# Start-up loads regrouped: base weight fetched as two halves, small constant loads issued from GpSimd, PE warm-up and pre-gather work resized

A Trainium2 kernel in raw Bass, reviewed for correctness before it was run.

## The reference

~~~python
import numpy as np
import jax
import jax.numpy as jnp
def _softmax(x, axis=-1):
    return jax.nn.softmax(x, axis=axis)
def _gelu(x):
    return jax.nn.gelu(x, approximate=True)
def _silu(x):
    return jax.nn.silu(x)
def _sigmoid(x):
    return jax.nn.sigmoid(x)
def _layernorm(x, axis=-1, eps=1e-05):
    m = jnp.mean(x, axis=axis, keepdims=True)
    v = jnp.var(x, axis=axis, keepdims=True)
    return (x - m) / jnp.sqrt(v + eps)
def _scatter_add(tgt, idx, src, axis=0):
    return tgt.at[idx].add(src)
def _segment_sum(src, seg, n):
    return jax.ops.segment_sum(src, seg, n)
kernel_name = 'mk_adaln_ffn_d2_seqx_r8_348193'
def setup_inputs(seed: int=0):
    np.random.seed(seed)
    _w = jnp.asarray
    def _rec_inputs():
        import jax
        import jax.numpy as jnp
        _rk = jax.random.key(seed)
        x = 0.0001734 + 0.8201 * jax.random.normal(jax.random.fold_in(_rk, 1), (64, 32, 512), jnp.float32)
        _lenS = 32 - jax.random.randint(jax.random.fold_in(_rk, 7), (64,), 0, max(1, 32 // 4) + 1, jnp.int32)
        _lenS2 = 32 - jax.random.randint(jax.random.fold_in(_rk, 8), (64,), 0, max(1, 32 // 4) + 1, jnp.int32)
        itok_B_0_7 = jax.random.randint(jax.random.fold_in(_rk, 11), (64,), 0, 8, jnp.int32)
        itok_B_2182_4065 = jax.random.randint(jax.random.fold_in(_rk, 13), (64,), 2182, 4066, jnp.int32)
        return (x, itok_B_0_7, itok_B_2182_4065, _lenS)
    x, itok_B_0_7, itok_B_2182_4065, _lenS = _rec_inputs()
    def _L0_cond_setup():
        import jax, jax.numpy as jnp
        import numpy as np
        SESSION_CHANNELS = [128, 160, 192, 224, 240, 248, 252, 32]
        N_SESS = len(SESSION_CHANNELS)
        B, MAX_C, MAX_T = (16, 32, 512)
        HID, N_SRC = (64, 32)
        key = jax.random.key(seed)
        ks = jax.random.split(key, 7)
        session_ids = jax.random.randint(ks[0], (B,), 0, N_SESS)
        chan_table = jnp.asarray(SESSION_CHANNELS)
        channel_counts = chan_table[session_ids]
        seq_lens = jax.random.randint(ks[1], (B,), MAX_T // 2, MAX_T + 1)
        x = jax.random.normal(ks[2], (B, MAX_C, MAX_T), jnp.float32)
        cmask = (jnp.arange(MAX_C)[None, :] < channel_counts[:, None]).astype(x.dtype)
        tmask = (jnp.arange(MAX_T)[None, :] < seq_lens[:, None]).astype(x.dtype)
        x = x * cmask[:, :, None] * tmask[:, None, :]
        lim1 = 1.0 / np.sqrt(MAX_C)
        W_sess = jax.random.uniform(ks[3], (N_SESS, MAX_C, HID), jnp.float32, -lim1, lim1)
        b_sess = jax.random.uniform(ks[4], (N_SESS, HID), jnp.float32, -lim1, lim1)
        lim2 = 1.0 / np.sqrt(HID)
        W2 = jax.random.uniform(ks[5], (HID, N_SRC), jnp.float32, -lim2, lim2)
        b2 = jax.random.uniform(ks[6], (N_SRC,), jnp.float32, -lim2, lim2)
        return dict(x=x, session_ids=session_ids, channel_counts=channel_counts, seq_lens=seq_lens, W_sess=W_sess, b_sess=b_sess, W2=W2, b2=b2)
    _L0_cond_all = _L0_cond_setup()
    _L0_cond_in = {k: v for k, v in _L0_cond_all.items() if k in ('W_sess', 'b_sess', 'W2', 'b2')}
    del _L0_cond_all
    def _L0_ffn_setup():
        import jax, jax.numpy as jnp
        import numpy as np
        LORA_R = 16
        SCALE = 16.0 / np.sqrt(16.0)
        NUM_EXPERTS = 4
        TOP_K = 2
        IN_F = 512
        OUT_F = 512
        key = jax.random.key(seed)
        k_x, k_a, k_b, k_r = jax.random.split(key, 4)
        x = jax.random.normal(k_x, (2, 256, IN_F), dtype=jnp.float32)
        A = jax.random.normal(k_a, (NUM_EXPERTS, LORA_R, IN_F), dtype=jnp.float32) * (1.0 / np.sqrt(IN_F))
        B = jax.random.normal(k_b, (NUM_EXPERTS, OUT_F, LORA_R), dtype=jnp.float32) * 0.02
        Wr = jax.random.normal(k_r, (NUM_EXPERTS, IN_F), dtype=jnp.float32) * 0.02
        return {'x': x, 'A': A, 'B': B, 'Wr': Wr}
    _L0_ffn_all = _L0_ffn_setup()
    _L0_ffn_in = {k: v for k, v in _L0_ffn_all.items() if k in ('A', 'B', 'Wr')}
    del _L0_ffn_all
    def _L1_cond_setup():
        import jax, jax.numpy as jnp
        import numpy as np
        TOP_K = 2
        LANG_BIAS = 5.0
        SCALING = 32.0 / 16.0
        LANGUAGE_PAD_ID = -1
        key = jax.random.key(seed)
        ks = jax.random.split(key, 6)
        B, T, D, O, E, R = (4, 256, 512, 512, 8, 16)
        x = jax.random.normal(ks[0], (B, T, D), dtype=jnp.float32)
        language_ids = jax.random.randint(ks[1], (B,), 0, E).astype(jnp.int64)
        W = jax.random.normal(ks[2], (O, D), dtype=jnp.float32) * (1.0 / np.sqrt(D))
        Wr = jax.random.normal(ks[3], (E, D), dtype=jnp.float32) * (1.0 / np.sqrt(D))
        A = jax.random.normal(ks[4], (E, R, D), dtype=jnp.float32) * (1.0 / np.sqrt(D))
        Bm = jax.random.normal(ks[5], (O, R), dtype=jnp.float32) * 0.0
        Bm = jnp.broadcast_to(Bm, (E, O, R)) + jax.random.normal(ks[5], (E, O, R), dtype=jnp.float32) * 0.02
        return {'x': x, 'language_ids': language_ids, 'W': W, 'Wr': Wr, 'A': A, 'B': Bm}
    _L1_cond_all = _L1_cond_setup()
    _L1_cond_in = {k: v for k, v in _L1_cond_all.items() if k in ('W', 'Wr', 'A', 'B')}
    del _L1_cond_all
    def _L1_ffn_setup():
        import math
        import jax, jax.numpy as jnp
        import numpy as np
        SCALING = 16.0 / 32.0
        def real_fourier_orthogonal_multiply(c):
            n = c.shape[-1]
            sqrt_n = math.sqrt(n)
            pair_scale = math.sqrt(n / 2.0)
            max_f = (n - 1) // 2
            work = c.astype(jnp.float32)
            dc = (work[..., 0] * sqrt_n)[..., None].astype(jnp.complex64)
            cos = work[..., 1:1 + 2 * max_f:2] * pair_scale
            sin = work[..., 2:2 + 2 * max_f:2] * pair_scale
            mid = (cos - 1j * sin).astype(jnp.complex64)
            parts = [dc, mid]
            if n % 2 == 0:
                parts.append((work[..., -1] * sqrt_n)[..., None].astype(jnp.complex64))
            spectrum = jnp.concatenate(parts, axis=-1)
            return jnp.fft.irfft(spectrum, n=n, axis=-1).astype(c.dtype)
        key = jax.random.key(seed)
        ks = jax.random.split(key, 9)
        B, S, D_in, D_out, R0, R1, E = (4, 256, 512, 512, 32, 8, 3)
        x = jax.random.normal(ks[0], (B, S, D_in), dtype=jnp.float32)
        W_base = jax.random.normal(ks[1], (D_out, D_in), dtype=jnp.float32) * 0.02
        b_base = jax.random.normal(ks[2], (D_out,), dtype=jnp.float32) * 0.02
        enc0 = jax.random.normal(ks[3], (R0, D_in), dtype=jnp.float32) * 0.02
        enc1 = jax.random.normal(ks[4], (R1, D_in), dtype=jnp.float32) * 0.02
        coefs0 = jax.random.normal(ks[5], (E, D_out, R0), dtype=jnp.float32) * 0.02
        coefs1 = jax.random.normal(ks[6], (E, D_out, R1), dtype=jnp.float32) * 0.02
        mask0 = jax.random.randint(ks[7], (E, D_out, R0), 0, 2).astype(bool)
        mask1 = jax.random.randint(ks[8], (E, D_out, R1), 0, 2).astype(bool)
        return dict(x=x, W_base=W_base, b_base=b_base, enc0=enc0, enc1=enc1, coefs0=coefs0, coefs1=coefs1, mask0=mask0, mask1=mask1)
    _L1_ffn_all = _L1_ffn_setup()
    _L1_ffn_in = {k: v for k, v in _L1_ffn_all.items() if k in ('W_base', 'b_base', 'enc0', 'enc1', 'coefs0', 'coefs1', 'mask0', 'mask1')}
    del _L1_ffn_all
    return {'x': x, 'itok_B_0_7': itok_B_0_7, 'itok_B_2182_4065': itok_B_2182_4065, '_lenS': _lenS, 'L0_cond_W_sess': _L0_cond_in['W_sess'], 'L0_cond_b_sess': _L0_cond_in['b_sess'], 'L0_cond_W2': _L0_cond_in['W2'], 'L0_cond_b2': _L0_cond_in['b2'], 'L0_ffn_A': _L0_ffn_in['A'], 'L0_ffn_B': _L0_ffn_in['B'], 'L0_ffn_Wr': _L0_ffn_in['Wr'], 'L1_cond_W': _L1_cond_in['W'], 'L1_cond_Wr': _L1_cond_in['Wr'], 'L1_cond_A': _L1_cond_in['A'], 'L1_cond_B': _L1_cond_in['B'], 'L1_ffn_W_base': _L1_ffn_in['W_base'], 'L1_ffn_b_base': _L1_ffn_in['b_base'], 'L1_ffn_enc0': _L1_ffn_in['enc0'], 'L1_ffn_enc1': _L1_ffn_in['enc1'], 'L1_ffn_coefs0': _L1_ffn_in['coefs0'], 'L1_ffn_coefs1': _L1_ffn_in['coefs1'], 'L1_ffn_mask0': _L1_ffn_in['mask0'], 'L1_ffn_mask1': _L1_ffn_in['mask1']}
def reference(x, itok_B_0_7, itok_B_2182_4065, _lenS, L0_cond_W_sess, L0_cond_b_sess, L0_cond_W2, L0_cond_b2, L0_ffn_A, L0_ffn_B, L0_ffn_Wr, L1_cond_W, L1_cond_Wr, L1_cond_A, L1_cond_B, L1_ffn_W_base, L1_ffn_b_base, L1_ffn_enc0, L1_ffn_enc1, L1_ffn_coefs0, L1_ffn_coefs1, L1_ffn_mask0, L1_ffn_mask1):
    import jax
    import jax.numpy as jnp
    def _L0_cond_ref(x, session_ids, channel_counts, seq_lens, W_sess, b_sess, W2, b2):
        import jax, jax.numpy as jnp
        import numpy as np
        SESSION_CHANNELS = [128, 160, 192, 224, 240, 248, 252, 32]
        N_SESS = len(SESSION_CHANNELS)
        B, MAX_C, MAX_T = (16, 32, 512)
        HID, N_SRC = (64, 32)
        cmask = (jnp.arange(x.shape[1])[None, :] < channel_counts[:, None]).astype(x.dtype)
        xm = x * cmask[:, :, None]
        W = W_sess[session_ids]
        b = b_sess[session_ids]
        h = jnp.einsum('bct,bch->bht', xm, W) + b[:, :, None]
        h = jax.nn.gelu(h, approximate=False)
        out = jnp.einsum('bht,hs->bst', h, W2) + b2[None, :, None]
        tmask = (jnp.arange(x.shape[2])[None, :] < seq_lens[:, None]).astype(x.dtype)
        return out * tmask[:, None, :]
    def _L0_ffn_ref(x, A, B, Wr):
        import jax, jax.numpy as jnp
        import numpy as np
        LORA_R = 16
        SCALE = 16.0 / np.sqrt(16.0)
        NUM_EXPERTS = 4
        TOP_K = 2
        IN_F = 512
        OUT_F = 512
        orig_shape = x.shape
        flat = x.reshape(-1, orig_shape[-1])
        logits = flat @ Wr.T
        topk_vals, topk_idx = jax.lax.top_k(logits, TOP_K)
        T = flat.shape[0]
        neg_inf = jnp.finfo(logits.dtype).min
        sparse = jnp.full_like(logits, neg_inf)
        rows = jnp.arange(T)[:, None]
        sparse = sparse.at[rows, topk_idx].set(topk_vals)
        gates = jax.nn.softmax(sparse, axis=-1)
        mid = jnp.einsum('tf,erf->ter', flat, A)
        all_deltas = jnp.einsum('ter,eor->teo', mid, B) * SCALE
        delta = jnp.sum(gates[:, :, None] * all_deltas, axis=1)
        return delta.reshape(*orig_shape[:-1], -1)
    def _L1_cond_ref(x, language_ids, W, Wr, A, B):
        import jax, jax.numpy as jnp
        import numpy as np
        TOP_K = 2
        LANG_BIAS = 5.0
        SCALING = 32.0 / 16.0
        LANGUAGE_PAD_ID = -1
        base = jnp.einsum('btd,od->bto', x, W)
        E = Wr.shape[0]
        logits = jnp.einsum('btd,ed->bte', x.astype(jnp.float32), Wr.astype(jnp.float32))
        expert_targets = language_ids
        valid = expert_targets >= 0
        tgt = jnp.where(valid, expert_targets, 0)
        bias = jax.nn.one_hot(tgt, E, dtype=logits.dtype) * LANG_BIAS
        bias = jnp.where(valid[:, None], bias, 0.0)
        logits = logits + bias[:, None, :]
        topw, topi = jax.lax.top_k(logits, TOP_K)
        weights = jax.nn.softmax(topw, axis=-1)
        gates = jnp.sum(jax.nn.one_hot(topi, E, dtype=weights.dtype) * weights[..., None], axis=-2)
        gates = gates.astype(x.dtype)
        h = jnp.einsum('btd,erd->bter', x, A)
        lora_out = jnp.einsum('bter,bte,eor->bto', h, gates, B)
        return base + SCALING * lora_out
    def _L1_ffn_ref(x, W_base, b_base, enc0, enc1, coefs0, coefs1, mask0, mask1):
        import math
        import jax, jax.numpy as jnp
        import numpy as np
        SCALING = 16.0 / 32.0
        def real_fourier_orthogonal_multiply(c):
            n = c.shape[-1]
            sqrt_n = math.sqrt(n)
            pair_scale = math.sqrt(n / 2.0)
            max_f = (n - 1) // 2
            work = c.astype(jnp.float32)
            dc = (work[..., 0] * sqrt_n)[..., None].astype(jnp.complex64)
            cos = work[..., 1:1 + 2 * max_f:2] * pair_scale
            sin = work[..., 2:2 + 2 * max_f:2] * pair_scale
            mid = (cos - 1j * sin).astype(jnp.complex64)
            parts = [dc, mid]
            if n % 2 == 0:
                parts.append((work[..., -1] * sqrt_n)[..., None].astype(jnp.complex64))
            spectrum = jnp.concatenate(parts, axis=-1)
            return jnp.fft.irfft(spectrum, n=n, axis=-1).astype(c.dtype)
        base = jnp.einsum('bsd,od->bso', x, W_base) + b_base
        e0 = jnp.einsum('bsd,rd->bsr', x, enc0)
        e1 = jnp.einsum('bsd,rd->bsr', x, enc1)
        w0 = coefs0 * mask0.astype(coefs0.dtype)
        w1 = coefs1 * mask1.astype(coefs1.dtype)
        decoded = jnp.einsum('bsr,eor->ebso', e0, w0) + jnp.einsum('bsr,eor->ebso', e1, w1)
        transformed = real_fourier_orthogonal_multiply(decoded)
        update = transformed.sum(axis=0)
        return base + update * SCALING
    x = x + _L0_ffn_ref(_L0_cond_ref(x, itok_B_0_7, _lenS, itok_B_2182_4065, L0_cond_W_sess, L0_cond_b_sess, L0_cond_W2, L0_cond_b2), L0_ffn_A, L0_ffn_B, L0_ffn_Wr)
    x = x + _L1_ffn_ref(_L1_cond_ref(x, itok_B_0_7, L1_cond_W, L1_cond_Wr, L1_cond_A, L1_cond_B), L1_ffn_W_base, L1_ffn_b_base, L1_ffn_enc0, L1_ffn_enc1, L1_ffn_coefs0, L1_ffn_coefs1, L1_ffn_mask0, L1_ffn_mask1)
    return x
_drawn_inputs = setup_inputs
def setup_inputs(seed=0):
    import zlib
    import numpy as np
    out = dict(_drawn_inputs(seed))
    spreads = {}
    factors = {'L0_cond_b_sess': 3.636, 'L1_cond_Wr': 8.0, 'L1_ffn_enc1': 3.871, 'L1_ffn_coefs1': 4.098}
    for name, (base, spread) in spreads.items():
        noise = np.random.default_rng([zlib.crc32(name.encode()), seed]).standard_normal(out[name].shape)
        drawn = base * np.exp(spread * noise) if base else spread * noise
        out[name] = jnp.asarray(drawn.astype(out[name].dtype))
    for name, factor in factors.items():
        out[name] = (out[name] * factor).astype(out[name].dtype)
    return out
~~~

## The kernel before

This version passed the check below.

Parts that the change does not touch are left out, as marked.

~~~python
from contextlib import ExitStack
import numpy as np
import concourse.bass as bass
from concourse import mybir
class Tile:
    def __init__(self, n, c, ring, total):
        self.n, self.c, self.ring, self.total = n, c, ring, total
        self.slot = c % ring
    def __add__(self, d):
        return Tile(self.n, self.c + d, self.ring, self.total)
    def __sub__(self, d):
        return self + (-d)
    @property
    def real(self):
        return self.n is not None or 0 <= self.c < self.total
    @property
    def last(self):
        return self.n is None and self.c == self.total - 1
    @property
    def past(self):
        return self.n is None and self.c == self.total
    def count(self, per_tile=1, more=0):
        if self.n is None:
            return per_tile * self.c + more
        return self.n * (per_tile * self.ring) + (per_tile * self.c + more)
    def round(self, per_round, more=0):
        if self.n is None:
            return per_round * (self.c // self.ring) + more
        return self.n * per_round + (per_round * (self.c // self.ring) + more)
    def after(self, d):
        return self.n is not None or self.c >= d
def run_tiles(eng, ring, total, first, last, body, head=None):
    head = head or 2 * ring - 1
    rounds = (total - 2 - head) // ring
    stop = head + rounds * ring
    for c in range(first, head):
        body(Tile(None, c, ring, total))
    with eng.Fori(0, rounds) as n:
        for c in range(head, head + ring):
            body(Tile(n, c, ring, total))
    for c in range(stop, last + 1):
        body(Tile(None, c, ring, total))
def adaln_ffn(nc, x, session_ids, seq_lens, channel_counts, W_sess, b_sess, W2, b2, A0, B0, Wr0,
              W, Wr1, A1, B1, W_base, b_base, enc0, enc1, coefs0, coefs1, mask0, mask1, dft, out):
    fp32, f32r = mybir.dt.float32, mybir.dt.float32r
    i32, u8 = mybir.dt.int32, mybir.dt.uint8
    ALU = mybir.AluOpType
    ACT = mybir.ActivationFunctionType
    X = mybir.AxisListType.X
    ds = bass.ds
    NB, C, T = x.shape
    S, _, H = W_sess.shape
    P = 128
    QB = P // C
    NT = NB // QB
    NC = T // P
    E0, R = A0.shape[0], A0.shape[1]
    E1 = A1.shape[0]
    D = T
    K0, K1 = E0 * R, E1 * R
    NM = K0 + E0
    R0, R1 = enc0.shape[0], enc1.shape[0]
    RE = R0 + R1
    NE = coefs0.shape[0]
    L1C = K1 + E1
    NX = L1C + D
    OA = D // 2
    half_x = (slice(0, L1C + OA), slice(L1C + OA, NX))
    NX0, NX1 = L1C + OA, D - OA
    LANG_BIAS, SCALE0, SCALE1, NEG = 5.0, 4.0, 2.0, -3.0e38
    WARM_UP, KEEP_UP = 6, 4
    HP = P // 2
    x_groups = x.rearrange("(g j b) c t -> (b c) g j t", j=2, b=QB // 2)
    x_tiles = x.rearrange("(g b) c t -> (b c) g t", b=QB)
    out_tiles = out.rearrange("(g b) c t -> (b c) g t", b=QB)
    ctx = ExitStack()
    with ctx:
        def sb(name, shape, dt=fp32):
            return ctx.enter_context(nc.sbuf_tensor(name, shape, dt))
        def sem(name):
            return ctx.enter_context(nc.semaphore(name))
        bank = [ctx.enter_context(nc.psum_tensor(f"bank{k}", [P, 512], fp32)) for k in range(8)]
        ident = sb("ident", [P, P])
        delta = sb("delta", [P, C])
        quad = sb("quad", [P, QB])
        p_col = sb("p_col", [P, 1])
        t_col = sb("t_col", [P, NC])
        pair = sb("pair", [P, QB // 2])
        quad_no = sb("quad_no", [P, 1])
        quad_tmp = sb("quad_tmp", [P, 2])
        in_quad = sb("in_quad", [P, 1])
        rev0 = sb("rev0", [P, E0])
        rev1 = sb("rev1", [P, E1])
        lane1 = sb("lane1", [P, E1])
        table = sb("table", [P, 2])
        id_b = sb("id_b", [P, NB], i32)
        cc_b = sb("cc_b", [P, NB], i32)
        sl_b = sb("sl_b", [P, NB], i32)
        id_tok = sb("id_tok", [P, NT])
        t_mask = sb("t_mask", [P, NC, NB])
        id_eq = sb("id_eq", [P, 2, NB])
        id_sel = sb("id_sel", [P, 2, NB])
        select = sb("select", [P, 2 * NB, C], f32r)
        one_hot = sb("one_hot", [S, NB])
        w_sess = sb("w_sess", [P, 2, H])
        w_sess2 = sb("w_sess2", [P, 2, 2, H], f32r)
        b_sess2 = sb("b_sess2", [S, 2, H])
        w_up = sb("w_up", [P, 2, NT, H])
        w_low = sb("w_low", [P, NT, H])
        h_bias = sb("h_bias", [P, NB // 2])
        w2_blk = sb("w2_blk", [P, 2 * C])
        b2_b = sb("b2_b", [P, C])
        routers = sb("routers", [NM + E1, D])
        routersT = sb("routersT", [P, NC, NM + E1])
        w_nat = sb("w_nat", [P, NC, D])
        wbase_nat = sb("wbase_nat", [P, NC, D])
        dft_sb = sb("dft_sb", [P, NC, D])
        enc = sb("enc", [P, D])
        coef = [sb(f"coef{a}", [P, NE, NC * n]) for a, n in enumerate((R0, R1))]
        mask = [sb(f"mask{a}", [P, NE, NC * n], u8) for a, n in enumerate((R0, R1))]
        wsum = sb("wsum", [P, NC, P])
        w_h, w_l = (select[:, k * NB:(k + 1) * NB, :].rearrange("p b c -> p (b c)").rearrange("p (k n) -> p k n", k=NC)
                    for k in range(2))
        wb_h = sb("wb_h", [P, NC, D], f32r)
        wb_l = sb("wb_l", [P, NC, D], f32r)
        a1_nat = sb("a1_nat", [P, D])
        b1_t = sb("b1_t", [P, E1 * NC, R])
        b0_t = sb("b0_t", [P, E0 * NC, R])
        b0_h = sb("b0_h", [P, NC, 2, K0], f32r)
        b0_l = sb("b0_l", [P, NC, 2, K0], f32r)
        b1_h = sb("b1_h", [P, NC, K1], f32r)
        b1_l = sb("b1_l", [P, NC, K1], f32r)
        mxh = sb("mxh", [P, NC, NX], f32r)
        mxl = sb("mxl", [P, NC, NX], f32r)
        enc_up, enc_low, g_parts = (mxl[:, k, 0:D] for k in range(3))
        bmh = sb("bmh", [P, NX], f32r)
        bml = sb("bml", [P, NX], f32r)
        m2h = sb("m2h", [P, D], f32r)
        m2l = sb("m2l", [P, D], f32r)
        bias_b = sb("bias_b", [P, D])
        xn = sb("xn", [P, 3, 2, T])
        xg = [sb(f"xg{k}", [P, 2, T], f32r) for k in range(3)]
        wg_up = [sb(f"wg_up{k}", [P, 2, QB // 2, H], f32r) for k in range(3)]
        wg_low = [sb(f"wg_low{k}", [P, QB // 2, H], f32r) for k in range(3)]
        hact = sb("hact", [P, 3, 2, T])
        ysum = sb("ysum", [P, 3, NC, QB, C])
        y0 = sb("y0", [P, 3, NC, QB, C])
        mid = sb("mid", [P, NT, NM])
        r0 = [sb(f"r0_{k}", [P, NT, E0]) for k in range(7)]
        s0 = [sb(f"s0_{k}", [P, NT]) for k in range(8)]
        gates0 = sb("gates0", [P, NT, E0])
        lang = sb("lang", [P, NT, E1])
        xs = dft_sb
        xth, xtl = ([buf[:, part, :].rearrange("p (k n) -> p k n", k=NC) for buf in xg] for part in range(2))
        gm = sb("gm", [P, 3, 2, K0])
        gmt = [buf[:, :, :].rearrange("p b h -> p (b h)") for buf in wg_low]
        gh = sb("gh", [P, 3, K1])
        ght_h, ght_l = ([buf[:, part, :, :].rearrange("p b h -> p (b h)") for buf in wg_up] for part in range(2))
        r1 = [sb(f"r1_{k}", [P, E1]) for k in range(7)]
        s1 = [sb(f"s1_{k}", [P, 1]) for k in range(9)]
        o_sb = wbase_nat
        ids_in, lens_in, sess_in, bsess_in, w2_in, b2_in = map(sem, ("ids_in", "lens_in", "sess_in", "bsess_in", "w2_in", "b2_in"))
        routers_in, coef_in, dft_in, enc_in = map(sem, ("routers_in", "coef_in", "dft_in", "enc_in"))
        w_in, a1_in, b1_in, b0_in, bias_in = map(sem, ("w_in", "a1_in", "b1_in", "b0_in", "bias_in"))
        wbase_in = [sem(f"wbase_in{k}") for k in range(NC)]
        table_used = sem("table_used")
        zeroed, consts, ident_ready = sem("zeroed"), sem("consts"), sem("ident_ready")
        prep, bias_hot = sem("prep"), sem("bias_hot")
        select_first, select_last = sem("select_first"), sem("select_last")
        id_sel_ready = sem("id_sel_ready")
        first_doubled, rest_doubled, pair_ready = sem("first_doubled"), sem("rest_doubled"), sem("pair_ready")
        wsel_done, small_done = sem("wsel_done"), sem("small_done")
        wsess_split, wsel_saved, hbias_saved = sem("wsess_split"), sem("wsel_saved"), sem("hbias_saved")
        routersT_saved, wsum_step = sem("routersT_saved"), sem("wsum_step")
        w_h_ready, w_split, b1_split = sem("w_h_ready"), sem("w_split"), sem("b1_split")
        b0_split = [sem(f"b0_split{k}") for k in range(2)]
        wbh_saved = sem("wbh_saved")
        x1_in = [sem(f"x1_in{k}") for k in range(3)]
        xh_ready, xl_ready, wb_ready = sem("xh_ready"), sem("xl_ready"), sem("wb_ready")
        a_done, h_ready = sem("a_done"), sem("h_ready")
        y_done, ysum_ready, y0_ready = sem("y_done"), sem("ysum_ready"), sem("y0_ready")
        mid_done, mid_saved = sem("mid_done"), sem("mid_saved")
        g_done, g_up_saved, g_low_saved, wb_done, wb_saved = map(sem, ("g_done", "g_up_saved", "g_low_saved", "wb_done", "wb_saved"))
        enc_up_ready, enc_low_ready = sem("enc_up_ready"), sem("enc_low_ready")
        a1t_done, a1h_ready, a1l_ready, wr1_split = sem("a1t_done"), sem("a1h_ready"), sem("a1l_ready"), sem("wr1_split")
        m1_done, mx_ready, mxh_ready, mxl_ready = sem("m1_done"), sem("mx_ready"), sem("mxh_ready"), sem("mxl_ready")
        m2_done, m2h_ready, m2l_ready = sem("m2_done"), sem("m2h_ready"), sem("m2l_ready")
        bm_done, bmh_ready, bml_ready = sem("bm_done"), sem("bmh_ready"), sem("bml_ready")
        route0, gap0_ready, exp0_ready, gates0_ready = sem("route0"), sem("gap0_ready"), sem("exp0_ready"), sem("gates0_ready")
        x2_in = [sem(f"x2_in{k}") for k in range(3)]
        xt_done, xth_ready, xtl_ready = sem("xt_done"), sem("xth_ready"), sem("xtl_ready")
        gm_ready, gmt_done, gmth_ready, gmtl_ready = sem("gm_ready"), sem("gmt_done"), sem("gmth_ready"), sem("gmtl_ready")
        l1_done, x_done, route1, gap1_ready, exp1_ready = sem("l1_done"), sem("x_done"), sem("route1"), sem("gap1_ready"), sem("exp1_ready")
        gh_ready, ght_done, ghth_ready, ghtl_ready = sem("gh_ready"), sem("ght_done"), sem("ghth_ready"), sem("ghtl_ready")
        out_done, out_saved, half_saved, gate1 = sem("out_done"), sem("out_saved"), sem("half_saved"), sem("gate1")
        stored = [sem(f"stored{k}") for k in range(3)]
        bank_a, bank_y, bank_mid = bank[0:2], (bank[2], bank[3], bank[5]), bank[4]
        slots = [(bank[0], bank[1]), (bank[2], bank[3]), (bank[4], bank[5])]
        bank_g, bank_x = bank[6], bank[7]
        bank_bm = bank[5], bank[3]
        bank_wb = bank[4:8]
        bank_small, bank_g_t, bank_a1 = bank[2], bank[3], bank[5]
        psum_hbias = bank_small[:, 0:NB]
        psum_routers = bank_small[:, NB:NB + NC * (NM + E1)].rearrange("p (k n) -> p k n", k=NC)
        def select_part(engine, k):
            n = NB // 2
            return engine.tensor_tensor(
                select[:, k * n:(k + 1) * n, :],
                id_sel[:, :, :].rearrange("p j b -> p (j b)")[:, k * n:(k + 1) * n].unsqueeze(2).to_broadcast([P, n, C]),
                delta[:, :].unsqueeze(1).to_broadcast([P, n, C]), ALU.mult)
        block = ctx.enter_context(nc.Block())
        @block.sync
        def _(sp):
            def load(t):
                if not t.real:
                    return
                if t.after(3):
                    sp.wait_ge(xl_ready, t.count(2, -4))
                for half in range(2):
                    sp.dma_start(xn[half * HP:(half + 1) * HP, t.slot, :, :],
                                 x_groups[:, ds(t.count(), 1), :, :].squeeze(1)).then_inc(x1_in[t.slot], 16)
            def double_w(first, last, doubled):
                for j in range(2):
                    here, there = slice(j * HP, (j + 1) * HP), slice((1 - j) * HP, (2 - j) * HP)
                    sp.dma_start(w_up[there, j, first:last, :], w_up[here, j, first:last, :]).then_inc(doubled, 16)
            sp.dma_start(id_b[:, :], session_ids.partition_broadcast(P)).then_inc(ids_in, 16)
            sp.dma_start(cc_b[:, :], channel_counts.partition_broadcast(P)).then_inc(ids_in, 16)
            sp.dma_start(w_sess[:, :, :], W_sess.rearrange("(j s) c h -> (s c) j h", j=2)).then_inc(sess_in, 16)
            for k in range(NC):
                sp.dma_start(wbase_nat[:, k, :], W_base[k * P:(k + 1) * P, :]).then_inc(wbase_in[k], 16)
            sp.dma_start(b_sess2[:, :, :], b_sess.unsqueeze(1).to_broadcast([S, 2, H])).then_inc(bsess_in, 16)
            sp.dma_start(routers[0:K0, :], A0.rearrange("e r t -> (e r) t")).then_inc(routers_in, 16)
            sp.dma_start(routers[K0:NM, :], Wr0).then_inc(routers_in, 16)
            sp.dma_start(routers[NM:NM + E1, :], Wr1).then_inc(routers_in, 16)
            sp.dma_start(sl_b[:, :], seq_lens.partition_broadcast(P)).then_inc(lens_in, 16)
            sp.dma_start(b2_b[:, :], b2.partition_broadcast(P)).then_inc(b2_in, 16)
            sp.wait_ge(zeroed, 8 + QB)
            sp.dma_start(w2_blk[0:H, 0:C], W2).then_inc(w2_in, 16)
            sp.dma_start(w2_blk[H:2 * H, C:2 * C], W2).then_inc(w2_in, 16)
            for half in range(2):
                sp.dma_start(enc[half * HP:half * HP + R0, :], enc0).then_inc(enc_in, 16)
                sp.dma_start(enc[half * HP + R0:half * HP + RE, :], enc1).then_inc(enc_in, 16)
            load(Tile(None, 0, 3, NT))
            sp.wait_ge(wsel_saved, 3)
            double_w(0, 4, first_doubled)
            load(Tile(None, 1, 3, NT))
            load(Tile(None, 2, 3, NT))
            sp.wait_ge(wsel_saved, 12)
            double_w(4, NT, rest_doubled)
            load(Tile(None, 3, 3, NT))
            load(Tile(None, 4, 3, NT))
            sp.dma_start(a1_nat[:, :], A1.rearrange("e r d -> (e r) d")).then_inc(a1_in, 16)
            for k in range(2):
                sp.dma_start(w_nat[:, k * NC // 2:(k + 1) * NC // 2, :],
                             W.rearrange("(k p) n -> p k n", p=P)[:, k * NC // 2:(k + 1) * NC // 2, :]).then_inc(w_in, 16)
                load(Tile(None, 5 + k, 3, NT))
            sp.dma_start(b1_t[:, :, :], B1.rearrange("e (k p) r -> p (e k) r", p=P)).then_inc(b1_in, 16)
            load(Tile(None, 7, 3, NT))
            sp.dma_start(b0_t[:, :, :], B0.rearrange("e (k p) r -> p (e k) r", p=P)).then_inc(b0_in, 16)
            sp.dma_start(bias_b[:, :], b_base.partition_broadcast(P)).then_inc(bias_in, 16)
            run_tiles(sp, 3, NT, 8, NT - 1, load, head=8)
            sp.wait_ge(g_done, 1)
            def load2(t):
                if not t.real:
                    return
                if t.after(3):
                    sp.wait_ge(xt_done, t.count(1, -2))
                sp.dma_start(xs[:, t.slot, :], x_tiles[:, ds(t.count(), 1), :].squeeze(1)).then_inc(x2_in[t.slot], 16)
            def store(t):
                if not t.real:
                    return
                sp.wait_ge(half_saved, t.count(1, 1))
                if t.n is None and t.c == NT - 1:
                    sp.dma_start(out_tiles[:, t.c, 0:OA], o_sb[:, t.slot, 0:OA]).then_inc(stored[t.slot], 16)
                    sp.wait_ge(out_saved, NT)
                    sp.dma_start(out_tiles[:, t.c, OA:D], o_sb[:, t.slot, OA:D]).then_inc(stored[t.slot], 16)
                    return
                sp.wait_ge(out_saved, t.count(1, 1))
                sp.dma_start(out_tiles[:, ds(t.count(), 1), :].squeeze(1), o_sb[:, t.slot, :]).then_inc(stored[t.slot], 16)
            def step(t):
                load2(t + 2)
                store(t - 2)
            run_tiles(sp, 3, NT, -2, NT + 1, step)
            for k in range(3):
                sp.wait_ge(stored[k], 16 * (len(range(k, NT, 3)) + (k == (NT - 1) % 3)))
        @block.gpsimd
        def _(pool):
            g = nc.gpsimd
            g.memset(ident[:, :], 0.0).then_inc(zeroed, 1)
            g.memset(delta[:, :], 0.0).then_inc(zeroed, 1)
            g.memset(quad[:, :], 1.0).then_inc(zeroed, 1)
            g.iota(p_col[:, :], pattern=[[0, 1]], base=0, channel_multiplier=1,
                   allow_small_or_imprecise_dtypes=True).then_inc(consts, 1)
            g.iota(t_col[:, :], pattern=[[P, NC]], base=0, channel_multiplier=1,
                   allow_small_or_imprecise_dtypes=True).then_inc(consts, 1)
            g.iota(rev0[:, :], pattern=[[-1, E0]], base=E0, channel_multiplier=0,
                   allow_small_or_imprecise_dtypes=True).then_inc(consts, 1)
            g.iota(rev1[:, :], pattern=[[-1, E1]], base=E1, channel_multiplier=0,
                   allow_small_or_imprecise_dtypes=True).then_inc(consts, 1)
            g.iota(lane1[:, :], pattern=[[1, E1]], base=0, channel_multiplier=0,
                   allow_small_or_imprecise_dtypes=True).then_inc(consts, 1)
            pool.wait_ge(zeroed, 3)
            for q in range(QB):
                g.affine_select(out=delta[:, :], in_=delta[:, :], compare_op=ALU.not_equal, fill=1.0,
                                base=-C * q, pattern=[[-1, C]], channel_multiplier=1).then_inc(zeroed, 1)
                pool.wait_ge(zeroed, 4 + q)
            g.affine_select(out=quad[:, :], in_=quad[:, :], compare_op=ALU.is_ge, fill=0.0,
                            base=0, pattern=[[-C, QB]], channel_multiplier=1).then_inc(zeroed, 1)
            pool.wait_ge(zeroed, 4 + QB)
            g.affine_select(out=quad[:, :], in_=quad[:, :], compare_op=ALU.is_ge, fill=0.0,
                            base=C - 1, pattern=[[C, QB]], channel_multiplier=-1).then_inc(zeroed, 1)
            g.affine_select(out=ident[:, :], in_=ident[:, :], compare_op=ALU.not_equal, fill=1.0,
                            base=0, pattern=[[-1, P]], channel_multiplier=1).then_inc(ident_ready, 1)
            g.memset(w2_blk[:, :], 0.0).then_inc(zeroed, 1)
            g.memset(enc[:, :], 0.0).then_inc(zeroed, 1)
            g.memset(wsum[:, :, :], 0.0).then_inc(zeroed, 1)
            pool.wait_ge(id_sel_ready, 2)
            select_part(g, 3).then_inc(select_last, 1)
            def spread_w(t):
                if not t.real:
                    return
                if t.after(3):
                    pool.wait_ge(a_done, t.count(2, -4))
                if t.n is None and t.c == 0:
                    pool.wait_ge(pair_ready, 1)
                    pool.wait_ge(wsel_saved, 3)
                    pool.wait_ge(first_doubled, 32)
                if t.n is None and t.c == 4:
                    pool.wait_ge(wsel_saved, 12)
                    pool.wait_ge(rest_doubled, 32)
                up = [P, 2, QB // 2, H]
                g.tensor_tensor(wg_up[t.slot][:, :, :, :], w_up[:, :, ds(t.count(), 1), :].to_broadcast(up),
                                pair[:, :].unsqueeze(1).unsqueeze(3).to_broadcast(up), ALU.mult).then_inc(wb_ready, 1)
                low = [P, QB // 2, H]
                g.tensor_tensor(wg_low[t.slot][:, :, :], w_low[:, ds(t.count(), 1), :].to_broadcast(low),
                                pair[:, :].unsqueeze(2).to_broadcast(low), ALU.mult).then_inc(wb_ready, 1)
            def mask_y(t):
                if not t.real:
                    return
                pool.wait_ge(ysum_ready, t.count(1, 1))
                if t.after(3):
                    pool.wait_ge(mid_done, t.count(1, -2))
                g.tensor_tensor(y0[:, t.slot, :, :, :], ysum[:, t.slot, :, :, :],
                                t_mask[:, :, ds(t.count(QB), QB)].unsqueeze(3).to_broadcast([P, NC, QB, C]),
                                ALU.mult).then_inc(y0_ready, 1)
            def step(t):
                spread_w(t + 1)
                mask_y(t - 1)
            run_tiles(pool, 3, NT, -1, NT + 1, step)
            def gate_l0(t):
                if not t.real:
                    return
                if t.after(3):
                    pool.wait_ge(gmt_done, t.count(1, -2))
                shape = [P, 2, E0, R]
                g.tensor_tensor(gm[:, t.slot, :, :].rearrange("p a (e r) -> p a e r", e=E0),
                                mid[:, ds(t.count(), 1), 0:K0].rearrange("p a (e r) -> p a e r", e=E0).to_broadcast(shape),
                                gates0[:, ds(t.count(), 1), :].unsqueeze(3).to_broadcast(shape),
                                ALU.mult).then_inc(gm_ready, 1)
            pool.wait_ge(gates0_ready, 1)
            run_tiles(pool, 3, NT, -2, NT + 1, lambda t: gate_l0(t + 2))
        @block.scalar
        def _(act):
            a = nc.scalar
            act.wait_ge(consts, 5)
            a.activation(table[:, 0:1], p_col[:, :], ACT.Gelu).then_inc(table_used, 1)
# ... lines 367 to 387 left out
            def save_wsel(k):
# ... lines 389 to 391 left out
                for j in range(2):
                    half = slice(j * HP, (j + 1) * HP)
                    a.activation(w_up[half, j, four, :], gathered[half, :, 0, :], ACT.Copy).then_inc(wsel_saved, 1)
                a.activation(w_low[:, four, :], gathered[:, :, 1, :], ACT.Copy).then_inc(wsel_saved, 1)
            save_wsel(0)
            save_wsel(1)
            save_wsel(2)
            save_wsel(3)
            act.wait_ge(enc_in, 64)
            a.activation(enc_up, enc[:, :], ACT.Copy).then_inc(enc_up_ready, 1)
            act.wait_ge(small_done, 1)
            for k in range(2):
# ... lines 404 to 465 left out
        def _(dve):
# ... lines 467 to 485 left out
            dve.wait_ge(id_sel_ready, 2)
            dve.wait_ge(zeroed, 5 + QB)
            select_part(v, 0).then_inc(select_first, 1)
            v.tensor_tensor(pair[:, :], quad[:, 0:QB // 2], quad[:, QB // 2:QB], ALU.add).then_inc(pair_ready, 1)
# ... lines 490 to 497 left out
            def step(t):
                u = t + 1
                if u.real:
                    dve.wait_ge(xh_ready, u.count(1, 1))
                    for j in range(2):
                        low = slice((1 - j) * HP, (2 - j) * HP)
                        v.tensor_tensor(xg[u.slot][low, j, :], xn[low, u.slot, j, :], xg[u.slot][low, j, :].bitcast(fp32),
                                        ALU.subtract).then_inc(xl_ready, 1)
                u = t - 1
                if u.real:
# ... lines 508 to 510 left out
                    v.tensor_tensor(ysum[:, u.slot, :, :, :].rearrange("p k b c -> p (k b) c"),
                                    bank_y[u.slot][:, :].rearrange("p (n c) -> p n c", c=C),
                                    b2_b[:, :].unsqueeze(1).to_broadcast([P, NC * QB, C]), ALU.add).then_inc(ysum_ready, 1)
                u = t - 2
                if u.real:
# ... lines 516 to 520 left out
            dve.wait_ge(wsum_step, 2)
            dve.wait_ge(zeroed, 8 + QB)
            parts = [(wsum[:, :, cols], [coef[a][:, e, :].rearrange("p (k r) -> p k r", k=NC) for e in range(NE)])
                     for a, cols in enumerate((slice(0, R0), slice(R0, RE)))]
            for dst, terms in parts:
                v.tensor_tensor(dst, terms[0], terms[1], ALU.add).then_inc(wsum_step, 1)
# ... lines 527 to 530 left out
            dve.wait_ge(wsum_step, 2 * NE)
            v.tensor_copy(wsum[:, :, HP:HP + RE], wsum[:, :, 0:RE]).then_inc(wsum_step, 1)
            dve.wait_ge(enc_up_ready, 1)
            v.tensor_tensor(enc_low[0:HP, :], enc[0:HP, :], enc_up[0:HP, :].bitcast(fp32), ALU.subtract).then_inc(enc_low_ready, 1)
            dve.wait_ge(hbias_saved, 2)
            v.tensor_copy(routersT[:, :, :], psum_routers).then_inc(routersT_saved, 1)
            dve.wait_ge(lens_in, 16)
            for k in range(NC):
                v.tensor_scalar(t_mask[:, k, :], sl_b[:, :], t_col[:, k:k + 1], None, ALU.is_gt).then_inc(prep, 1)
            dve.wait_ge(b2_in, 16)
            step(Tile(None, -1, 3, NT))
            dve.wait_ge(g_up_saved, 1)
            v.tensor_tensor(g_parts[HP:P, :], bank_g_t[HP:P, :], g_parts[HP:P, :].bitcast(fp32), ALU.subtract).then_inc(g_low_saved, 1)
            step(Tile(None, 0, 3, NT))
            step(Tile(None, 1, 3, NT))
# ... lines 546 to 683 left out
                    output(old, 1)
                if t.real:
                    dve.wait_ge(l1_done, t.count(1, 1))
                    v.tensor_tensor(l, slots[t.slot][0][:, K1:L1C], lang[:, ds(t.count(), 1), :].squeeze(1),
                                    ALU.add).then_inc(route1, 1)
                chained(t, 1)
                if t.real:
                    v.tensor_reduce(top, l, X, ALU.max).then_inc(route1, 1)
                chained(t, 2)
                if t.real:
                    v.scalar_tensor_tensor(w, l, top, rev1[:, :], ALU.is_equal, ALU.mult).then_inc(route1, 1)
                chained(t, 3)
                if t.real:
                    v.tensor_reduce(best, w, X, ALU.max).then_inc(route1, 1)
                chained(t, 4)
                if t.real:
                    v.tensor_scalar(hot1, w, best, None, ALU.is_equal).then_inc(route1, 1)
                chained(t, 5)
                if t.real:
                    v.scalar_tensor_tensor(l2, hot1, NEG, l, ALU.mult, ALU.add).then_inc(route1, 1)
                if u.real:
                    dve.wait_ge(ghth_ready, u.count(1, 1))
                    v.tensor_tensor(ght_l[u.slot][:, :], bank_g[:, 0:P], ght_h[u.slot][:, :].bitcast(fp32),
                                    ALU.subtract).then_inc(ghtl_ready, 1)
                if t.past:
                    output(old, 1)
            step2(Tile(None, -1, 3, NT))
            for k in range(2):
                dve.wait_ge(bmh_ready, k + 1)
                v.tensor_tensor(bml[:, half_x[k]], bank_bm[k][:, 0:(NX0, NX1)[k]],
                                bmh[:, half_x[k]].bitcast(fp32), ALU.subtract).then_inc(bml_ready, 1)
            run_tiles(dve, 3, NT, 0, NT + 1, step2)
        @block.tensor
        def _(pe):
            mm = nc.tensor.matmul
            def gather(first, last):
                for t in range(first, last):
                    for j in range(2):
                        done = mm(bank[t // 4][:, (t % 4) * 2 * H:(t % 4 + 1) * 2 * H],
                                  select[:, j * NB + t * QB:j * NB + (t + 1) * QB, :].rearrange("p b c -> p (b c)"),
                                  w_sess2[:, j, :, :].rearrange("p a h -> p (a h)"), start=(j == 0), stop=(j == 1))
                    if t % 4 == 3:
                        done.then_inc(wsel_done, 1)
            pe.wait_ge(ident_ready, 1)
            for _ in range(WARM_UP):
                mm(bank[7][:, 0:P], ident[:, :], ident[:, :], start=True, stop=True)
            def turn_wbase(k):
                pe.wait_ge(wbase_in[k], 16)
                for m in range(NC):
                    mm(bank_wb[m][:, k * P:(k + 1) * P], wbase_nat[:, k, m * P:(m + 1) * P], ident[:, :],
                       start=(k == 0), stop=False)
            BEFORE = 3
            for k in range(BEFORE):
                turn_wbase(k)
            pe.wait_ge(wsess_split, 2)
            pe.wait_ge(select_first, 2)
            gather(0, NT // 2)
            pe.wait_ge(select_last, 2)
            gather(NT // 2, NT)
            for k in range(BEFORE, NC):
                turn_wbase(k)
            pe.wait_ge(bsess_in, 16)
            pe.wait_ge(bias_hot, 1)
            pe.wait_ge(wsel_saved, 9)
            mm(psum_hbias, b_sess2[:, :, :].rearrange("s a h -> s (a h)"), one_hot[:, :], start=True, stop=True)
            pe.wait_ge(routers_in, 48)
            n = NM + E1
            for k in range(NC):
                last = nc.tensor.transpose(psum_routers[:, k, :], routers[:, k * P:(k + 1) * P], ident[0:n, 0:n])
            last.then_inc(small_done, 1)
            pe.wait_ge(dft_in, 16)
            pe.wait_ge(wsum_step, 2 * NE + 1)
            pe.wait_ge(wsel_saved, 12)
            for k in range(NC):
                last = mm(bank_g_t[:, :], wsum[:, k, :], dft_sb[:, k, :], start=(k == 0), stop=(k == NC - 1))
            last.then_inc(g_done, 1)
            def step(t):
                u = t
                if u.real:
                    pe.wait_ge(xl_ready, u.count(2, 2))
                    pe.wait_ge(wb_ready, u.count(2, 2))
                    for j in range(2):
                        up = slice(j * HP, (j + 1) * HP)
                        if u.after(1):
                            pe.wait_ge(h_ready, u.count(2, j - 1))
                        else:
                            pe.wait_ge(wsel_saved, 3 * j + 3)
                        mm(bank_a[j][:, :], wg_up[u.slot][:, j, :, :].rearrange("p b h -> p (b h)"), xg[u.slot][:, j, :],
                           start=True, stop=False)
                        mm(bank_a[j][:, :], wg_low[u.slot][up, :, :].rearrange("p b h -> p (b h)"), xg[u.slot][up, j, :],
                           start=False, stop=True).then_inc(a_done, 1)
                u = t - 1
                if u.real:
                    if u.after(3):
                        pe.wait_ge(ysum_ready, u.count(1, -2))
                    elif u.c == 0:
                        pe.wait_ge(w2_in, 32)
                        pe.wait_ge(routersT_saved, 1)
                    else:
                        pe.wait_ge(*((g_low_saved, 1), (wb_saved, 2))[u.c - 1])
                    for j in range(2):
                        pe.wait_ge(h_ready, u.count(2, j + 1))
                        for k in range(NC):
                            last = mm(bank_y[u.slot][:, k * P + j * 2 * C:k * P + (j + 1) * 2 * C],
                                      hact[:, u.slot, j, k * P:(k + 1) * P], w2_blk[:, :], start=True, stop=True)
                    last.then_inc(y_done, 1)
                u = t - 2
# ... lines 791 to 804 left out
            for m in range(NC):
                at = slice(m * P, (m + 1) * P)
                mm(bank_wb[m][:, :], enc_up[:, at], g_parts, start=False, stop=False)
                mm(bank_wb[m][:, :], enc_low[0:HP, at], g_parts[0:HP, :], start=False, stop=True).then_inc(wb_done, 1)
            step(Tile(None, 1, 3, NT))
            run_tiles(pe, 3, NT, 2, NT, step)
# ... lines 811 to 835 left out
            def step2(t):
# ... lines 837 to 875 left out
                if t.past:
                    for _ in range(KEEP_UP):
                        mm(bank_x[:, 0:P], ident[:, :], ident[:, :], start=True, stop=True)
                u = t
# ... lines 880 to 919 left out
_INS = ["x", "itok_B_0_7", "itok_B_2182_4065", "_lenS", "L0_cond_W_sess", "L0_cond_b_sess", "L0_cond_W2", "L0_cond_b2",
# ... lines 921 to 931 left out
def kernel(**inputs):
# ... lines 933 to 940 left out
    args = [nc.dram_tensor(n, a.shape, mybir.dt.from_np(a.dtype), kind="ExternalInput").ap() for n, a in arrays.items()]
    out = nc.dram_tensor("out_0", arrays["in_x"].shape, mybir.dt.float32, kind="ExternalOutput").ap()
# ... lines 943 to 946 left out
~~~

## The change

The change shortens the start-up phase. `W_base` arrives in two larger transfers instead of four, each with its own semaphore, and PE turns two of its four row blocks before the session-weight gather. The small loads of `enc`, `w2_blk`, `sl_b` and `b2_b` leave the SP queue for the GpSimd queue, which already produces the zeros that two of them need. SP then reaches the first `x` tile without waiting for those zeros, and two more warm-up matmuls keep PE busy meanwhile.

~~~diff
--- before.py
+++ after.py
@@ -67,9 +67,9 @@
     OA = D // 2
     half_x = (slice(0, L1C + OA), slice(L1C + OA, NX))
     NX0, NX1 = L1C + OA, D - OA
     LANG_BIAS, SCALE0, SCALE1, NEG = 5.0, 4.0, 2.0, -3.0e38
-    WARM_UP, KEEP_UP = 6, 4
+    WARM_UP, KEEP_UP = 8, 4
     HP = P // 2
     x_groups = x.rearrange("(g j b) c t -> (b c) g j t", j=2, b=QB // 2)
     x_tiles = x.rearrange("(g b) c t -> (b c) g t", b=QB)
     out_tiles = out.rearrange("(g b) c t -> (b c) g t", b=QB)
@@ -161,9 +161,9 @@
         o_sb = wbase_nat
         ids_in, lens_in, sess_in, bsess_in, w2_in, b2_in = map(sem, ("ids_in", "lens_in", "sess_in", "bsess_in", "w2_in", "b2_in"))
         routers_in, coef_in, dft_in, enc_in = map(sem, ("routers_in", "coef_in", "dft_in", "enc_in"))
         w_in, a1_in, b1_in, b0_in, bias_in = map(sem, ("w_in", "a1_in", "b1_in", "b0_in", "bias_in"))
-        wbase_in = [sem(f"wbase_in{k}") for k in range(NC)]
+        wbase_in = [sem(f"wbase_in{k}") for k in range(2)]
         table_used = sem("table_used")
         zeroed, consts, ident_ready = sem("zeroed"), sem("consts"), sem("ident_ready")
         prep, bias_hot = sem("prep"), sem("bias_hot")
         select_first, select_last = sem("select_first"), sem("select_last")
@@ -225,22 +225,15 @@
                     sp.dma_start(w_up[there, j, first:last, :], w_up[here, j, first:last, :]).then_inc(doubled, 16)
             sp.dma_start(id_b[:, :], session_ids.partition_broadcast(P)).then_inc(ids_in, 16)
             sp.dma_start(cc_b[:, :], channel_counts.partition_broadcast(P)).then_inc(ids_in, 16)
             sp.dma_start(w_sess[:, :, :], W_sess.rearrange("(j s) c h -> (s c) j h", j=2)).then_inc(sess_in, 16)
-            for k in range(NC):
-                sp.dma_start(wbase_nat[:, k, :], W_base[k * P:(k + 1) * P, :]).then_inc(wbase_in[k], 16)
+            for k in range(2):
+                sp.dma_start(wbase_nat[:, k * NC // 2:(k + 1) * NC // 2, :],
+                             W_base.rearrange("(k p) n -> p k n", p=P)[:, k * NC // 2:(k + 1) * NC // 2, :]).then_inc(wbase_in[k], 16)
             sp.dma_start(b_sess2[:, :, :], b_sess.unsqueeze(1).to_broadcast([S, 2, H])).then_inc(bsess_in, 16)
             sp.dma_start(routers[0:K0, :], A0.rearrange("e r t -> (e r) t")).then_inc(routers_in, 16)
             sp.dma_start(routers[K0:NM, :], Wr0).then_inc(routers_in, 16)
             sp.dma_start(routers[NM:NM + E1, :], Wr1).then_inc(routers_in, 16)
-            sp.dma_start(sl_b[:, :], seq_lens.partition_broadcast(P)).then_inc(lens_in, 16)
-            sp.dma_start(b2_b[:, :], b2.partition_broadcast(P)).then_inc(b2_in, 16)
-            sp.wait_ge(zeroed, 8 + QB)
-            sp.dma_start(w2_blk[0:H, 0:C], W2).then_inc(w2_in, 16)
-            sp.dma_start(w2_blk[H:2 * H, C:2 * C], W2).then_inc(w2_in, 16)
-            for half in range(2):
-                sp.dma_start(enc[half * HP:half * HP + R0, :], enc0).then_inc(enc_in, 16)
-                sp.dma_start(enc[half * HP + R0:half * HP + RE, :], enc1).then_inc(enc_in, 16)
             load(Tile(None, 0, 3, NT))
             sp.wait_ge(wsel_saved, 3)
             double_w(0, 4, first_doubled)
             load(Tile(None, 1, 3, NT))
@@ -315,8 +308,16 @@
             g.memset(enc[:, :], 0.0).then_inc(zeroed, 1)
             g.memset(wsum[:, :, :], 0.0).then_inc(zeroed, 1)
             pool.wait_ge(id_sel_ready, 2)
             select_part(g, 3).then_inc(select_last, 1)
+            pool.wait_ge(zeroed, 8 + QB)
+            for half in range(2):
+                g.dma_start(enc[half * HP:half * HP + R0, :], enc0).then_inc(enc_in, 16)
+                g.dma_start(enc[half * HP + R0:half * HP + RE, :], enc1).then_inc(enc_in, 16)
+            g.dma_start(w2_blk[0:H, 0:C], W2).then_inc(w2_in, 16)
+            g.dma_start(w2_blk[H:2 * H, C:2 * C], W2).then_inc(w2_in, 16)
+            g.dma_start(sl_b[:, :], seq_lens.partition_broadcast(P)).then_inc(lens_in, 16)
+            g.dma_start(b2_b[:, :], b2.partition_broadcast(P)).then_inc(b2_in, 16)
             def spread_w(t):
                 if not t.real:
                     return
                 if t.after(3):
@@ -727,13 +728,14 @@
             pe.wait_ge(ident_ready, 1)
             for _ in range(WARM_UP):
                 mm(bank[7][:, 0:P], ident[:, :], ident[:, :], start=True, stop=True)
             def turn_wbase(k):
-                pe.wait_ge(wbase_in[k], 16)
+                if k % (NC // 2) == 0:
+                    pe.wait_ge(wbase_in[k // (NC // 2)], 16)
                 for m in range(NC):
                     mm(bank_wb[m][:, k * P:(k + 1) * P], wbase_nat[:, k, m * P:(m + 1) * P], ident[:, :],
                        start=(k == 0), stop=False)
-            BEFORE = 3
+            BEFORE = 2
             for k in range(BEFORE):
                 turn_wbase(k)
             pe.wait_ge(wsess_split, 2)
             pe.wait_ge(select_first, 2)
~~~

## The check

The check is the build for the chip, then a run in the instruction-level simulator with its race detector on. The run must end, and the outputs must be finite and agree with the reference within bounds. The ways it can end:

A. it passes
B. a data race: two accesses to the same memory (SBUF, PSUM or DRAM) that nothing orders, a PSUM bank conflict among them
C. a semaphore race: a wait that different increments can meet, or an increment or clear that is not ordered with a wait and can change what the wait sees
D. deadlock or hang: instructions wait on each other for ever, whether the build finds the cycle, the simulator stops, or the run times out
E. NaN or inf turns up in an output or on the way
F. wrong values: finite, but they differ from the reference by more than the check allows
G. a read of memory that was never written or still holds another tile's data, or an access out of bounds
H. the build refuses the kernel: no space, an operand or instruction that the hardware rules do not allow, or a check of the builder such as low-precision accumulation
I. the chip stops the program with an error

## The review, before the run

With the reference shapes, NB=64, C=32, T=512, P=128, so QB=4, NT=16, NC=4.

**`wbase_nat` and `wbase_in`.** The two DMAs write `wbase_nat[:, 0:2, :]` and `[:, 2:4, :]` from `W_base.rearrange("(k p) n -> p k n", p=P)`. Element `[p, k, n]` is row `k*128+p`, the same layout as the four old loads, and `W` is already loaded this way. Each semaphore receives one 16. `turn_wbase` waits when `k % 2 == 0`: k=0 waits on `wbase_in[0]` and k=2 on `wbase_in[1]`. Blocks 1 and 3 follow in PE order behind a wait covering their half. No shown line indexes `wbase_in` beyond 1. The later reuse as `o_sb` still follows the PE reads.

**PSUM with `BEFORE = 2`.** Blocks 2 and 3 are now turned after the gather. The gather writes `bank[t // 4]` for t<16, which is banks 0–3. `bank_wb` is banks 4–7, so the open groups are untouched. Only k=0 uses `start=True`; blocks 1–3 go to disjoint columns whose written bits are clear, so they overwrite there. The Trainium skill's PSUM page states this rule. Warm-up writes `bank[7][:, 0:P]`, and the k=0 start on that bank clears it. Eight warm-ups instead of six change nothing else.

**`zeroed` on GpSimd.** There are three memsets (3), four `delta` selects (7), two `quad` selects (9), then the memsets of `w2_blk`, `enc` and `wsum` (12). `pool.wait_ge(zeroed, 8 + QB)` asks for 12, which is the total. It can be met only when all have completed, so the DMAs into `enc` and `w2_blk` cannot cross their memsets. The awaited increments stand earlier in the same queue, so this cannot hang.

**Moved loads.** `enc_in` gets 4×16=64 and ACT waits 64. `w2_in` gets 32 and PE waits 32 before the first y tile. `lens_in` and `b2_in` get 16 each, and DVE waits 16 on each. DVE's own read of `enc` follows `enc_up_ready`, which ACT raises after `enc_in`. No moved semaphore is shared between queues. Source and destination dtypes match and the destinations are SBUF. SWDGE accepts plain and broadcast copies, and descriptor counts are small (128 rows at most).

**SP without its wait.** After the removed `sp.wait_ge(zeroed, 8 + QB)`, SP issues `load(0)` into `xn`, which has no earlier owner. `double_w` still waits on `wsel_saved`. None of its later destinations is a buffer that GpSimd zeroes.

**Deadlock.** The least-trusted place is the GpSimd queue, because the moved loads now sit behind `pool.wait_ge(id_sel_ready, 2)`. That semaphore needs the session ids and channel counts, and SP still issues both first. DVE shows its `id_sel_ready` wait before its `lens_in` and `b2_in` waits. ACT waits on `enc_in` only after `save_wsel(3)`, whose gather needs `select_last`; `select_part(g, 3)` is issued before these DMAs. The DMAs wait for nothing from ACT, so no cycle appears. A hidden early wait on a moved semaphore could close one, but the shown order argues against it.

**Space.** The SBUF tensors add up to about 190 KiB per partition. That is below the roughly 208 KiB the skill's SBUF page leaves after the descriptor scratch, so the GpSimd DMAs need no extra room.

**Numerics.** The arithmetic is unchanged, and the gather and `W_base` transposes go to separate banks, so their reordering does not affect results.

Chances: A 91%, B 2%, C 1%, D 2%, E 0.5%, F 1%, G 1%, H 1%, I 0.5%.

Forecast: A

## The result

The version passed the check.

## Which parts matter

Each of these was run through the same check:

- the change without its part at lines 229 to 230 (from `for k in range(NC):`) of the kernel before: was refused by the build ("IndexError: list index out of range /   line 944, in kernel: adaln_ffn(nc, *args, out) /   line 212, in adaln_ffn: @block.sync")
- the change without its part at lines 235 to 242 (from `sp.dma_start(sl_b[:, :], seq_lens.partition_broadcast(P)).then_inc(len`) of the kernel before: failed with a data race ("RaceCondition: Single-core race (core 0) / WRITE(w2_blk) without proper synchronization with prior op WRITE(w2_blk) that updates w2_in to 16, but this WRITE only waited on w2_in >= 0. Both are SDMA packets (numbered per (queue, engine) ring, over the whole run, in the order their producers registered them): prior is packets on SWDGE queue 0 (qPoolDynamic) engines 0,1,2,3,4,5,6,7,8,9,10,11,12,13,14,15 (#4 on engine 0); current is packets on HWDGE queue of SP (qSPDynamicHW) engines 0,1,2,3,4,5,6,7,8,9,10,11,12,13,14,15 (#11 on engine 0): different DMA queu")
- the change without its part at lines 319 to 319 (from `def spread_w(t):`) of the kernel before: deadlocked ("DeadlockException: Deadlock detected! / simulate(): machine quiescent with 18 timeline(s) still parked — deadlock: /   core 0 I-1677: parked on SemWait { wait: SyncWait { sync_type: semaphore, id: 146, ant_name: Some("xl_ready"), wait_mode: sem_ge_imm, wait_value: Some(2), wait_reg: None }, receive_overhead_ns: 12 }")

## Why

**One issuer per moved load.** `w2_in` gets 16 from each of two DMAs, and PE waits `pe.wait_ge(w2_in, 32)`. With the SP copies kept beside the new GpSimd ones, the run failed: a write of `w2_blk` from SP's queue had no order with the write from `qPoolDynamic`. Both copies also raise `w2_in`, so the wait for 32 would no longer name two particular transfers. Removing the SP lines leaves two writes to disjoint quarters, `w2_blk[0:H, 0:C]` and `w2_blk[H:2 * H, C:2 * C]`, and a count that only those two can complete.

**The loads must exist somewhere.** With the GpSimd block left out, the run deadlocked. In code order ACT stands at `act.wait_ge(enc_in, 64)`, ahead of the activation that raises `enc_up_ready`. DVE waits with `dve.wait_ge(enc_up_ready, 1)` ahead of `step(Tile(None, -1, 3, NT))`, where the first two `xl_ready` increments stand. With no `enc` load, ACT cannot pass, DVE cannot pass, and `xl_ready` stays below 2. The message shows a wait for `xl_ready` of 2. Both SP's `load` of tile 3 (2*3-4) and PE's first step (2*0+2) wait for 2; the message does not say which of them it names. In the accepted version four DMAs give `enc_in` exactly 64.

**Zeros before data.** On GpSimd `zeroed` counts 3 memsets, 4 selects into `delta`, 2 into `quad` and 3 late memsets, 12 in all. `pool.wait_ge(zeroed, 8 + QB)` asks for 12, so `enc` and `w2_blk` are fully cleared before the DMAs are issued. A wait for 10 or less, which the memset of `enc` need not have reached, or the DMAs placed ahead of the wait, could let a memset and a DMA write the same bytes with nothing ordering them (not run).

**No cycle through the GpSimd queue.** Before the DMAs that queue waits for `id_sel_ready`, and `select_part(g, 3)` is issued first. ACT's `enc_in` wait follows `save_wsel(3)`, whose gather needs `select_last`. The DMAs wait for nothing that lies behind `enc_in`. Had they been put after `spread_w`'s trips, the first trip's waits on `wsel_saved` and `first_doubled` would have delayed them, and later trips wait on `a_done`, which depends on `enc_up_ready` through `xl_ready`. That placement could close a cycle (not run).

**`wbase_in` halves.** The list now has two entries. With the four old loads kept, the build stopped inside the SP block with "list index out of range". In the accepted version each half raises its own semaphore by 16, and `if k % (NC // 2) == 0` makes PE wait at k=0 and k=2. Blocks 1 and 3 follow in PE order behind the wait that covers them. The rearranged source puts row `k*128+p` at `[p, k, :]`, the old layout.

**PSUM.** The gather fills banks 0–3 and the `W_base` blocks use banks 4–7, so moving block 2 behind the gather puts no other write on its banks. Of the four `W_base` blocks only k=0 starts a bank; the later blocks go to columns whose written bits are clear. The warm-up matmuls on `bank[7]` come before that start.

The runs do not separate `WARM_UP = 8` or `BEFORE = 2`, and no timing is shown, so whether the start-up became shorter is open. Lines left out of the listing rest on the pass alone.

## On a chip

The pass says nothing about speed: the Trainium skill's SBUF page states that a DVE instruction in a two-port mode locks GpSimd out of writing DMA descriptors, so the loads moved to GpSimd may start late on a chip. The semaphore waits in the code should keep the results right in that case, but no chip run is shown.

## The review in hindsight

The forecast of A was right. The deciding step was the work on the GpSimd queue: it named that queue the least trusted place, put `select_part(g, 3)` ahead of the DMAs, and concluded that "The DMAs wait for nothing from ACT, so no cycle appears". The counts "`enc_in` gets 4×16=64 and ACT waits 64" and "It can be met only when all have completed", that is 12 of 12 for `zeroed`, closed the other half.

The reduced runs fit these counts. Leaving the loads out starves `enc_in`, and keeping both copies breaks the review's statement that "No moved semaphore is shared between queues". Its check that no shown line indexes `wbase_in` beyond 1 matches the IndexError that came when the old loop was kept. No real flaw stands out; the review rightly said that a hidden early wait on a moved semaphore could still matter.

## What to carry to other kernels

When loads move from one queue to another, check that the old issue is gone and the new one is there: both copies together raced on `w2_blk`, and with neither copy the run deadlocked. Count the increments of every moved semaphore against its waits, and place the new issue in its queue behind a wait for any earlier write of its destination and ahead of anything that needs the loaded data. When a list of semaphores shrinks, change the producers and the waiters together; here the old producer loop was refused at build.
